# Start-up phase reworked: load order, dense features loaded in two halves, one-hot build and table lookups in half-table steps, later dense layer-1 products

A Trainium2 kernel in raw Bass, reviewed for correctness before it was run.

## The reference

~~~python
import numpy as np
import jax
import jax.numpy as jnp
def _softmax(x, axis=-1):
    return jax.nn.softmax(x, axis=axis)
def _gelu(x):
    return jax.nn.gelu(x, approximate=True)
def _silu(x):
    return jax.nn.silu(x)
def _sigmoid(x):
    return jax.nn.sigmoid(x)
def _layernorm(x, axis=-1, eps=1e-05):
    m = jnp.mean(x, axis=axis, keepdims=True)
    v = jnp.var(x, axis=axis, keepdims=True)
    return (x - m) / jnp.sqrt(v + eps)
def _scatter_add(tgt, idx, src, axis=0):
    return tgt.at[idx].add(src)
def _segment_sum(src, seg, n):
    return jax.ops.segment_sum(src, seg, n)
kernel_name = 'mk_dlrm_tower_d1_rec_r8_282c28'
def setup_inputs(seed: int=0):
    np.random.seed(seed)
    _w = jnp.asarray
    def _rec_inputs():
        import jax
        import jax.numpy as jnp
        _tk = jax.random.key(seed)
        ids = jnp.stack([jax.random.randint(jax.random.fold_in(_tk, 200 + f), (2048,), 0, v, jnp.int32) for f, v in enumerate([1250, 1250, 125000, 1000, 1000, 1000, 12500, 1250, 1000, 1250, 1000, 1000, 1250, 12500, 1250, 12500, 1000, 1250, 1000, 1250, 12500, 1000, 1000, 12500, 1250, 12500])], axis=1)
        tbl_0 = 0.05 * jax.random.normal(jax.random.fold_in(_tk, 500 + 0), (1250, 128), jnp.float32)
        tbl_1 = 0.05 * jax.random.normal(jax.random.fold_in(_tk, 500 + 1), (1250, 128), jnp.float32)
        tbl_2 = 0.05 * jax.random.normal(jax.random.fold_in(_tk, 500 + 2), (125000, 128), jnp.float32)
        tbl_3 = 0.05 * jax.random.normal(jax.random.fold_in(_tk, 500 + 3), (1000, 128), jnp.float32)
        tbl_4 = 0.05 * jax.random.normal(jax.random.fold_in(_tk, 500 + 4), (1000, 128), jnp.float32)
        tbl_5 = 0.05 * jax.random.normal(jax.random.fold_in(_tk, 500 + 5), (1000, 128), jnp.float32)
        tbl_6 = 0.05 * jax.random.normal(jax.random.fold_in(_tk, 500 + 6), (12500, 128), jnp.float32)
        tbl_7 = 0.05 * jax.random.normal(jax.random.fold_in(_tk, 500 + 7), (1250, 128), jnp.float32)
        tbl_8 = 0.05 * jax.random.normal(jax.random.fold_in(_tk, 500 + 8), (1000, 128), jnp.float32)
        tbl_9 = 0.05 * jax.random.normal(jax.random.fold_in(_tk, 500 + 9), (1250, 128), jnp.float32)
        tbl_10 = 0.05 * jax.random.normal(jax.random.fold_in(_tk, 500 + 10), (1000, 128), jnp.float32)
        tbl_11 = 0.05 * jax.random.normal(jax.random.fold_in(_tk, 500 + 11), (1000, 128), jnp.float32)
        tbl_12 = 0.05 * jax.random.normal(jax.random.fold_in(_tk, 500 + 12), (1250, 128), jnp.float32)
        tbl_13 = 0.05 * jax.random.normal(jax.random.fold_in(_tk, 500 + 13), (12500, 128), jnp.float32)
        tbl_14 = 0.05 * jax.random.normal(jax.random.fold_in(_tk, 500 + 14), (1250, 128), jnp.float32)
        tbl_15 = 0.05 * jax.random.normal(jax.random.fold_in(_tk, 500 + 15), (12500, 128), jnp.float32)
        tbl_16 = 0.05 * jax.random.normal(jax.random.fold_in(_tk, 500 + 16), (1000, 128), jnp.float32)
        tbl_17 = 0.05 * jax.random.normal(jax.random.fold_in(_tk, 500 + 17), (1250, 128), jnp.float32)
        tbl_18 = 0.05 * jax.random.normal(jax.random.fold_in(_tk, 500 + 18), (1000, 128), jnp.float32)
        tbl_19 = 0.05 * jax.random.normal(jax.random.fold_in(_tk, 500 + 19), (1250, 128), jnp.float32)
        tbl_20 = 0.05 * jax.random.normal(jax.random.fold_in(_tk, 500 + 20), (12500, 128), jnp.float32)
        tbl_21 = 0.05 * jax.random.normal(jax.random.fold_in(_tk, 500 + 21), (1000, 128), jnp.float32)
        tbl_22 = 0.05 * jax.random.normal(jax.random.fold_in(_tk, 500 + 22), (1000, 128), jnp.float32)
        tbl_23 = 0.05 * jax.random.normal(jax.random.fold_in(_tk, 500 + 23), (12500, 128), jnp.float32)
        tbl_24 = 0.05 * jax.random.normal(jax.random.fold_in(_tk, 500 + 24), (1250, 128), jnp.float32)
        tbl_25 = 0.05 * jax.random.normal(jax.random.fold_in(_tk, 500 + 25), (12500, 128), jnp.float32)
        _rk = jax.random.fold_in(_tk, 7)
        r_dense_features = -0.000292821 + 1.00034 * jax.random.normal(jax.random.fold_in(_rk, 101), (2048, 128), jnp.float32)
        W_top1 = 0.0405887 * jax.random.normal(jax.random.fold_in(_tk, 801), (607, 512), jnp.float32)
        W_top2 = 0.0441942 * jax.random.normal(jax.random.fold_in(_tk, 802), (512, 256), jnp.float32)
        W_top3 = 0.0625 * jax.random.normal(jax.random.fold_in(_tk, 803), (256, 1), jnp.float32)
        b_top1 = jnp.zeros((512,), jnp.float32)
        b_top2 = jnp.zeros((256,), jnp.float32)
        return (r_dense_features, ids, tbl_0, tbl_1, tbl_2, tbl_3, tbl_4, tbl_5, tbl_6, tbl_7, tbl_8, tbl_9, tbl_10, tbl_11, tbl_12, tbl_13, tbl_14, tbl_15, tbl_16, tbl_17, tbl_18, tbl_19, tbl_20, tbl_21, tbl_22, tbl_23, tbl_24, tbl_25, W_top1, b_top1, W_top2, b_top2, W_top3)
    r_dense_features, ids, tbl_0, tbl_1, tbl_2, tbl_3, tbl_4, tbl_5, tbl_6, tbl_7, tbl_8, tbl_9, tbl_10, tbl_11, tbl_12, tbl_13, tbl_14, tbl_15, tbl_16, tbl_17, tbl_18, tbl_19, tbl_20, tbl_21, tbl_22, tbl_23, tbl_24, tbl_25, W_top1, b_top1, W_top2, b_top2, W_top3 = _rec_inputs()
    def _L0_rec_setup():
        import jax, jax.numpy as jnp
        import numpy as np
        F = 26
        _TRIU_I, _TRIU_J = np.triu_indices(F + 1, k=1)
        key = jax.random.key(seed)
        k1, k2 = jax.random.split(key)
        B, D = (4096, 128)
        dense_features = jax.random.normal(k1, (B, D), dtype=jnp.float32)
        sparse_features = jax.random.normal(k2, (B, F, D), dtype=jnp.float32)
        return {'dense_features': dense_features, 'sparse_features': sparse_features}
    _L0_rec_all = _L0_rec_setup()
    _L0_rec_in = {k: v for k, v in _L0_rec_all.items() if k in ()}
    del _L0_rec_all
    return {'r_dense_features': r_dense_features, 'ids': ids, 'tbl_0': tbl_0, 'tbl_1': tbl_1, 'tbl_2': tbl_2, 'tbl_3': tbl_3, 'tbl_4': tbl_4, 'tbl_5': tbl_5, 'tbl_6': tbl_6, 'tbl_7': tbl_7, 'tbl_8': tbl_8, 'tbl_9': tbl_9, 'tbl_10': tbl_10, 'tbl_11': tbl_11, 'tbl_12': tbl_12, 'tbl_13': tbl_13, 'tbl_14': tbl_14, 'tbl_15': tbl_15, 'tbl_16': tbl_16, 'tbl_17': tbl_17, 'tbl_18': tbl_18, 'tbl_19': tbl_19, 'tbl_20': tbl_20, 'tbl_21': tbl_21, 'tbl_22': tbl_22, 'tbl_23': tbl_23, 'tbl_24': tbl_24, 'tbl_25': tbl_25, 'W_top1': W_top1, 'b_top1': b_top1, 'W_top2': W_top2, 'b_top2': b_top2, 'W_top3': W_top3}
def reference(r_dense_features, ids, tbl_0, tbl_1, tbl_2, tbl_3, tbl_4, tbl_5, tbl_6, tbl_7, tbl_8, tbl_9, tbl_10, tbl_11, tbl_12, tbl_13, tbl_14, tbl_15, tbl_16, tbl_17, tbl_18, tbl_19, tbl_20, tbl_21, tbl_22, tbl_23, tbl_24, tbl_25, W_top1, b_top1, W_top2, b_top2, W_top3):
    import jax
    import jax.numpy as jnp
    def _L0_rec_ref(dense_features, sparse_features):
        import jax, jax.numpy as jnp
        import numpy as np
        F = 26
        _TRIU_I, _TRIU_J = np.triu_indices(F + 1, k=1)
        combined = jnp.concatenate([dense_features[:, None, :], sparse_features], axis=1)
        interactions = jnp.einsum('bfd,bgd->bfg', combined, combined)
        interactions_flat = interactions[:, _TRIU_I, _TRIU_J]
        return jnp.concatenate([dense_features, interactions_flat], axis=1)
    e = jnp.stack([tbl_0[ids[:, 0]], tbl_1[ids[:, 1]], tbl_2[ids[:, 2]], tbl_3[ids[:, 3]], tbl_4[ids[:, 4]], tbl_5[ids[:, 5]], tbl_6[ids[:, 6]], tbl_7[ids[:, 7]], tbl_8[ids[:, 8]], tbl_9[ids[:, 9]], tbl_10[ids[:, 10]], tbl_11[ids[:, 11]], tbl_12[ids[:, 12]], tbl_13[ids[:, 13]], tbl_14[ids[:, 14]], tbl_15[ids[:, 15]], tbl_16[ids[:, 16]], tbl_17[ids[:, 17]], tbl_18[ids[:, 18]], tbl_19[ids[:, 19]], tbl_20[ids[:, 20]], tbl_21[ids[:, 21]], tbl_22[ids[:, 22]], tbl_23[ids[:, 23]], tbl_24[ids[:, 24]], tbl_25[ids[:, 25]]], axis=1)
    z = _L0_rec_ref(r_dense_features, e)
    z = z.reshape(z.shape[0], -1)
    h = jnp.concatenate([z, r_dense_features], axis=1)
    h = jnp.maximum(h @ W_top1 + b_top1, 0.0)
    h = jnp.maximum(h @ W_top2 + b_top2, 0.0)
    y = h @ W_top3
    return y
_drawn_inputs = setup_inputs
def setup_inputs(seed=0):
    import zlib
    import numpy as np
    out = dict(_drawn_inputs(seed))
    spreads = {'b_top1': (0.0, 0.1), 'b_top2': (0.0, 0.1)}
    factors = {}
    for name, (base, spread) in spreads.items():
        noise = np.random.default_rng([zlib.crc32(name.encode()), seed]).standard_normal(out[name].shape)
        drawn = base * np.exp(spread * noise) if base else spread * noise
        out[name] = jnp.asarray(drawn.astype(out[name].dtype))
    for name, factor in factors.items():
        out[name] = (out[name] * factor).astype(out[name].dtype)
    return out
~~~

## The kernel before

This version passed the check below.

~~~python
from contextlib import ExitStack
import numpy as np
import concourse.bass as bass
from concourse import mybir
F32 = mybir.dt.float32
F16 = mybir.dt.float16
BF16 = mybir.dt.bfloat16
I16 = mybir.dt.int16
I32 = mybir.dt.int32
ALU = mybir.AluOpType
ACT = mybir.ActivationFunctionType
B, D, NF = 2048, 128, 27
NE = NF - 1
P = 128
TILES = B // P
SLOTS = 32
NJ = NF - 1
Q, G = 4, P // 4
N1, N2 = 512, 256
VOCAB = [1250, 1250, 125000, 1000, 1000, 1000, 12500, 1250, 1000, 1250, 1000, 1000, 1250, 12500, 1250,
         12500, 1000, 1250, 1000, 1250, 12500, 1000, 1000, 12500, 1250, 12500]
VS = 1000
VC = 8
VPAD = VC * P
NHOT = 8
PER_GROUP = 4
LOOKED = [f for f, v in enumerate(VOCAB) if v == VS][:NHOT]
FETCHED = [f for f in range(NE) if f not in LOOKED]
NFETCH = len(FETCHED)
SLOT_FEATURE = [0] + [f + 1 for f in FETCHED] + [f + 1 for f in LOOKED]
NFIRST = 8
def groups_of(t):
    slots = list(range(1, 1 + NFETCH))
    groups = [slots[a:a + PER_GROUP] for a in range(0, NFETCH, PER_GROUP)]
    if t < 2:
        extra = list(range(1 + NFETCH + NFIRST, NF))
        groups += [extra[a:a + PER_GROUP] for a in range(0, len(extra), PER_GROUP)]
    return groups
GROUPS = [(t, slots) for t in range(TILES) for slots in groups_of(t)]
FIRST = [[t for t, _ in GROUPS].index(t) for t in range(TILES)] + [len(GROUPS)]
PLACES = 13
ROWS_AT = [16 * sum(len(s) for _, s in GROUPS[i % PLACES:i + 1:PLACES]) for i in range(len(GROUPS))]
PER_PAIR = [NFIRST] + [NHOT] * (TILES // 2 - 1)
LOOK_AT = [sum(PER_PAIR[:k]) for k in range(TILES // 2 + 1)]
RING = 4
XT = 4
WIDE = 2 * P
HALVES = 2
ROW = P * NF + SLOTS - NF
BG = G // HALVES
RECTS = []
_at = 0
for _s in range(0, NJ, 3):
    _c = min(3, NJ - _s)
    RECTS.append((_s, _c, min(_s + 3, NJ), _at))
    _at += _c * RECTS[-1][2]
PAIRS = _at
KP = -(-PAIRS // P)
K1, K2 = KP + 1, N1 // P
M1, M2 = N1 // P, N2 // P
LOADS = 5
EARLY = 8
WIDE_PART = 512
DENSE_PARTS = [(j, m) for j in range(EARLY * P // WIDE_PART) for m in range(M1)]
BATCHES = [(t, t + 1) for t in range(0, TILES - 2, 2)] + [(TILES - 2,), (TILES - 1,)]
PARTS = [(0, 1), (2, 3)]
def pair_rows():
    rows = np.full(KP * P, -1, np.int64)
    for s, c, r, off in RECTS:
        for a in range(c):
            for i in range(r):
                j = s + a + 1
                if i < j:
                    x, y = sorted((SLOT_FEATURE[i], SLOT_FEATURE[j]))
                    rows[off + a * r + i] = D + x * NF - x * (x + 1) // 2 + y - x - 1
    return rows
def build(nc, dense_t, ids, ids_hot, tables, hot_tables, w1p, w1a, w1b, b1, w2, b2, w3, out):
    with ExitStack() as ctx:
        def sb(name, shape, dt=F32):
            return ctx.enter_context(nc.sbuf_tensor(name, shape, dt))
        def sem(name):
            return ctx.enter_context(nc.semaphore(name))
        ident = sb("ident", [P, P])
        ids_sb = sb("ids_sb", [P, TILES, NE], I32)
        ids_16 = sb("ids_16", [P, 2, NHOT, WIDE], I16)
        row_of = sb("row_of", [P, VC])
        emb = sb("emb", [P, PLACES, PER_GROUP, D])
        parts = sb("parts", [P, NHOT, 3, VC, D], BF16)
        onehot = sb("onehot", [P, RING, VC, WIDE], BF16)
        xt = sb("xt", [P, XT, ROW])
        stage = emb[:, PLACES - 4:PLACES, :, :].rearrange("p (k c) f d -> p k (c f) d", k=2)
        late = sb("late", [P, NJ * SLOTS + KP * WIDE + M2 * WIDE])
        rest = late[:, 0:2 * VC * D].rearrange("p (k c d) -> p k c d", k=2, c=VC)
        turned = late[:, 0:NJ * SLOTS].rearrange("p (j g) -> p j g", j=NJ)
        pairs_t = late[:, NJ * SLOTS:NJ * SLOTS + KP * WIDE].rearrange("p (c s) -> p c s", c=KP)
        h2 = late[:, NJ * SLOTS + KP * WIDE:].rearrange("p (m s) -> p m s", m=M2)
        dense_sb = sb("dense_sb", [P, B])
        pairs = sb("pairs", [P, 2, KP * P])
        h1 = sb("h1", [P, M1, WIDE])
        y_sb = sb("y_sb", [1, 2, WIDE])
        w1_sb = sb("w1_sb", [P, K1, N1])
        w1b_sb = h1[:, 0:N1 // WIDE, :].rearrange("p m s -> p (m s)")
        dense_1 = sb("dense_1", [P, M1, EARLY * P])
        w2_sb = sb("w2_sb", [P, K2, N2])
        w3_sb = sb("w3_sb", [P, M2])
        b1_sb = sb("b1_sb", [P, M1])
        b2_sb = sb("b2_sb", [P, M2])
        p_fetch = ctx.enter_context(nc.psum_tensor("p_fetch", [P, 2, PER_GROUP, P], F32))
        p_hot = ctx.enter_context(nc.psum_tensor("p_hot", [P, 2, 512], F32))
        pgram = ctx.enter_context(nc.psum_tensor("pgram", [P, HALVES, 512], F32))
        pmix = ctx.enter_context(nc.psum_tensor("pmix", [P, 512], F32))
        ph1 = ctx.enter_context(nc.psum_tensor("ph1", [P, 512], F32))
        ppairs = pmix[:, 0:KP * P].rearrange("p (k s) -> p k s", k=KP)
        s_zero = sem("s_zero")
        s_ident = sem("s_ident")
        s_row_of = sem("s_row_of")
        s_pads = sem("s_pads")
        s_ids = [sem("s_ids_first"), sem("s_ids_rest")]
        s_ids_hot = [sem(f"s_ids_hot{k}") for k in range(2)]
        s_dense = sem("s_dense")
        s_weights = sem("s_weights")
        s_w1ab = sem("s_w1ab")
        s_w1 = sem("s_w1")
        s_part_1 = sem("s_part_1")
        s_dense_1 = sem("s_dense_1")
        s_added = sem("s_added")
        s_stage = [sem(f"s_stage{k}") for k in range(2)]
        s_part = [sem(f"s_part{k}") for k in range(3)]
        s_rest = sem("s_rest")
        s_hot = sem("s_hot")
        s_looked = sem("s_looked")
        s_rows = [sem(f"s_rows{k}") for k in range(PLACES)]
        s_turned = sem("s_turned")
        s_x_fetch = sem("s_x_fetch")
        s_x_hot = sem("s_x_hot")
        s_x_dense = sem("s_x_dense")
        s_gram = sem("s_gram")
        s_flip = sem("s_flip")
        s_pick = [sem("s_pick_dve"), sem("s_pick_act")]
        s_pp = sem("s_pp")
        s_pe = sem("s_pe")
        s_l1 = sem("s_l1")
        s_r1 = sem("s_r1")
        s_l2 = sem("s_l2")
        s_r2 = sem("s_r2")
        s_l3 = sem("s_l3")
        s_y = sem("s_y")
        s_out = [sem("s_out0"), sem("s_out1")]
        block = ctx.enter_context(nc.Block())
        def wait(eng, s, value):
            if value > 0:
                eng.wait_ge(s, value)
        def features(t, first, n):
            rows = xt[:, t % XT, 0:P * NF].rearrange("p (g q f) -> p q g f", q=Q, f=NF)
            return rows[:, :, :, first:first + n]
        def pairs_bank(t):
            return ppairs if t < TILES - 1 else p_fetch[:, len(GROUPS) % 2, 0:KP, :]
        last_ph1 = [p_hot[:, 1, 0:P], p_fetch[:, (len(GROUPS) - 1) % 2, 0, :], p_hot[:, 0, 0:P], ph1[:, 0:P]]
        last_ph2 = [pgram[:, m, 0:P] for m in range(M2)]
        def layer1_bank(b, part):
            return p_hot[:, 0, :] if part == 1 and b == len(BATCHES) - 2 else ph1
        def width(b):
            return P * len(BATCHES[b])
        @block.sync
        def _(sp):
            def load_ids_hot(k):
                if k >= 2:
                    sp.wait_ge(s_hot, LOOK_AT[k - 1])
                sp.dma_start(ids_16[:, k % 2, :, :].rearrange("p n s -> p (n s)"),
                             ids_hot[k:k + 1, :].partition_broadcast(P)).then_inc(s_ids_hot[k % 2], 16)
            def load_table(n):
                if n >= 2:
                    sp.wait_ge(s_rest, n - 1)
                sp.dma_start(stage[:, n % 2, :, :],
                             hot_tables[n].rearrange("(p c) d -> p c d", c=VC)).then_inc(s_stage[n % 2], 16)
            def store(b):
                sp.wait_ge(s_y, b + 1)
                first = P * BATCHES[b][0]
                sp.dma_start(out[first:first + width(b), :].rearrange("s o -> o s"),
                             y_sb[:, b % 2, 0:width(b)]).then_inc(s_out[b % 2], 16)
            sp.dma_start(ids_sb[:, 0, :], ids[:, 0, :]).then_inc(s_ids[0], 16)
            load_table(0)
            load_ids_hot(0)
            sp.dma_start(w1_sb[:, KP, :], w1a).then_inc(s_w1ab, 16)
            sp.dma_start(w1b_sb, w1b).then_inc(s_w1ab, 16)
            load_table(1)
            sp.dma_start(dense_sb[:], dense_t).then_inc(s_dense, 16)
            sp.dma_start(ids_sb[:, 1:TILES, :], ids[:, 1:TILES, :]).then_inc(s_ids[1], 16)
            load_table(2)
            load_table(3)
            load_ids_hot(1)
            for n in range(4, NHOT):
                load_table(n)
            loads = [(w1_sb[:, 0:KP, :], w1p.rearrange("(c p) n -> p c n", p=P)),
                     (w2_sb[:], w2.rearrange("(c p) n -> p c n", p=P)),
                     (w3_sb[:], w3), (b1_sb[:], b1), (b2_sb[:], b2)]
            assert len(loads) == LOADS
            for dst, src in loads:
                sp.dma_start(dst, src).then_inc(s_weights, 16)
            for k in range(2, TILES // 2):
                load_ids_hot(k)
                if k >= 4:
                    store(k - 4)
            for b in range(TILES // 2 - 4, len(BATCHES)):
                store(b)
            for k in range(2):
                sp.wait_ge(s_out[k], 16 * len(BATCHES[k::2]))
        @block.gpsimd
        def _(pool):
            pool.memset(ident[:], 0.0).then_inc(s_zero, 1)
            pool.iota(row_of[:], pattern=[[1, VC]], base=0, channel_multiplier=VC,
                      allow_small_or_imprecise_dtypes=True).then_inc(s_row_of, 1)
            pool.wait_ge(s_zero, 1)
            pool.affine_select(out=ident[:], in_=ident[:], compare_op=ALU.not_equal, fill=1.0, base=0,
                               pattern=[[-1, P]], channel_multiplier=1).then_inc(s_ident, 1)
            def gather(i):
                t, slots = GROUPS[i]
                if i >= PLACES:
                    pool.wait_ge(s_turned, i - PLACES + 1)
                if i == PLACES - 4:
                    pool.wait_ge(s_rest, NHOT)
                for n, slot in enumerate(slots):
                    f = SLOT_FEATURE[slot] - 1
                    pool.indirect_dma_start(
                        out=emb[:, i % PLACES, n, :], out_offset=None, in_=tables[f],
                        in_offset=bass.IndirectOffsetOnAxis(ap=ids_sb[:, t, f:f + 1], axis=0),
                    ).then_inc(s_rows[i % PLACES], 16)
            pool.wait_ge(s_ids[0], 16)
            for i in range(FIRST[1]):
                gather(i)
            pool.wait_ge(s_ids[1], 16)
            for i in range(FIRST[1], len(GROUPS)):
                gather(i)
        @block.tensor
        def _(pe):
            def turn(t, g):
                i = FIRST[t] + g
                pe.wait_ge(s_rows[i % PLACES], ROWS_AT[i])
                wait(pe, s_x_fetch, i - 1)
                for n in range(len(GROUPS[i][1])):
                    last = pe.transpose(p_fetch[:, i % 2, n, :], emb[:, i % PLACES, n, :], ident[:])
                last.then_inc(s_turned, 1)
            def look(k, table):
                at = LOOK_AT[k] + table
                wait(pe, s_x_hot, at - 1)
                pe.wait_ge(s_hot, at + 1)
                if k < 2:
                    pe.wait_ge(s_part[2], table + 1)
                for part in range(3):
                    for v in range(VC):
                        last = pe.matmul(p_hot[:, at % 2, 0:WIDE], parts[:, table, part, v, :], onehot[:, at % RING, v, :],
                                         start=(part == 0 and v == 0), stop=(part == 2 and v == VC - 1))
                last.then_inc(s_looked, 1)
            def gram(t, half):
                if half == 0:
                    pe.wait_ge(s_x_fetch, FIRST[t + 1])
                    pe.wait_ge(s_x_hot, LOOK_AT[t // 2 + 1])
                    pe.wait_ge(s_x_dense, t + 1)
                wait(pe, s_flip, HALVES * (t - 1) + half + 1)
                for c in range(BG):
                    for q in range(Q):
                        first = ((half * BG + c) * Q + q) * NF
                        last = pe.matmul(pgram[SLOTS * q:SLOTS * q + SLOTS, half, c * NJ:c * NJ + NJ],
                                         xt[:, t % XT, first:first + SLOTS], xt[:, t % XT, first + 1:first + NF],
                                         start=True, stop=True)
                last.then_inc(s_gram, 1)
            def turn_pairs(t, b):
                for s in s_pick:
                    pe.wait_ge(s, t + 1)
                wait(pe, s_pe, t)
                if t == 0:
                    pe.wait_ge(s_dense_1, len(DENSE_PARTS))
                if t < TILES - 1:
                    wait(pe, s_y, b)
                else:
                    pe.wait_ge(s_x_fetch, len(GROUPS))
                for c in range(KP):
                    last = pe.transpose(pairs_bank(t)[:, c, :], pairs[:, t % 2, bass.ts(c, P)], ident[:])
                last.then_inc(s_pp, 1)
            def dense_part(i):
                j, m = DENSE_PARTS[i]
                if i == 0:
                    pe.wait_ge(s_dense, 16)
                    pe.wait_ge(s_w1, 1)
                wait(pe, s_dense_1, i - 1)
                pe.matmul((ph1, pmix)[i % 2][:, :], w1_sb[:, KP, bass.ts(m, P)],
                          dense_sb[:, WIDE_PART * j:WIDE_PART * (j + 1)], start=True, stop=True).then_inc(s_part_1, 1)
            def layer1(b, part):
                n = width(b)
                chunks = K1 if BATCHES[b][0] >= EARLY else KP
                pe.wait_ge(s_pe, BATCHES[b][-1] + 1)
                if b < len(BATCHES) - 2 or part == 0:
                    wait(pe, s_r1, 2 * b + part)
                else:
                    pe.wait_ge(s_x_hot, LOOK_AT[-1])
                if (b, part) == (0, 0):
                    pe.wait_ge(s_weights, 16 * LOADS)
                    pe.wait_ge(s_dense_1, len(DENSE_PARTS))
                for at, m in enumerate(PARTS[part]):
                    for c in range(chunks):
                        rhs = pairs_t[:, c, 0:n] if c < KP else dense_sb[:, P * BATCHES[b][0]:P * BATCHES[b][0] + n]
                        last = pe.matmul(layer1_bank(b, part)[:, at * n:at * n + n], w1_sb[:, c, bass.ts(m, P)], rhs,
                                         start=(c == 0), stop=(c == chunks - 1))
                last.then_inc(s_l1, 1)
            def layer2(b):
                n = width(b)
                wait(pe, s_y, b)
                for m in range(M2):
                    for c in range(K2):
                        if m == 0 and c % 2 == 0:
                            pe.wait_ge(s_r1, 2 * b + c // 2 + 1)
                        last = pe.matmul(pmix[:, m * n:m * n + n], w2_sb[:, c, bass.ts(m, P)], h1[:, c, 0:n],
                                         start=(c == 0), stop=(c == K2 - 1))
                last.then_inc(s_l2, 1)
            def layer3(b):
                n = width(b)
                pe.wait_ge(s_r2, b + 1)
                for c in range(M2):
                    last = pe.matmul(pmix[0:1, 0:n], w3_sb[:, c:c + 1], h2[:, c, 0:n], start=(c == 0),
                                     stop=(c == M2 - 1))
                last.then_inc(s_l3, 1)
            def last_layer1_dense():
                pe.wait_ge(s_x_fetch, len(GROUPS))
                pe.wait_ge(s_x_hot, LOOK_AT[-1])
                pe.wait_ge(s_r1, 2 * len(BATCHES) - 2)
                for m in range(M1):
                    pe.matmul(last_ph1[m], w1_sb[:, KP, bass.ts(m, P)], dense_sb[:, B - P:B], start=True, stop=False)
            def last_layers():
                b = len(BATCHES) - 1
                pe.wait_ge(s_pe, TILES)
                for m in range(M1):
                    for c in range(KP):
                        last = pe.matmul(last_ph1[m], w1_sb[:, c, bass.ts(m, P)], pairs_t[:, c, 0:P], start=False,
                                         stop=(c == KP - 1))
                    last.then_inc(s_l1, 1)
                for s in s_pick:
                    pe.wait_ge(s, TILES)
                for m in range(M2):
                    for c in range(K2):
                        if m == 0:
                            pe.wait_ge(s_r1, 2 * b + c + 1)
                        last = pe.matmul(last_ph2[m], w2_sb[:, c, bass.ts(m, P)], h1[:, c, 0:P], start=(c == 0),
                                         stop=(c == K2 - 1))
                    last.then_inc(s_l2, 1)
                pe.wait_ge(s_y, b)
                for c in range(M2):
                    pe.wait_ge(s_r2, b + c + 1)
                    last = pe.matmul(pmix[0:1, 0:P], w3_sb[:, c:c + 1], h2[:, c, 0:P], start=(c == 0), stop=(c == M2 - 1))
                last.then_inc(s_l3, 1)
            pe.wait_ge(s_ident, 1)
            for g in range(FIRST[1]):
                if g < NFIRST:
                    look(0, g)
                turn(0, g)
                dense_part(g)
            for table in range(FIRST[1], NFIRST):
                look(0, table)
                dense_part(table)
            pe.wait_ge(s_pads, 3)
            for t in range(1, TILES - 1):
                k = (t + 1) // 2
                if t % 2 == 1:
                    look(k, 0)
                    turn(t, 0)
                    gram(t - 1, 0)
                    look(k, 1)
                    turn(t, 1)
                    gram(t - 1, 1)
                    if t >= 3:
                        layer1((t - 3) // 2, 0)
                    turn(t, 2)
                    look(k, 2)
                    turn(t, 3)
                    if t >= 3:
                        layer1((t - 3) // 2, 1)
                    look(k, 3)
                    for g in range(4, FIRST[t + 1] - FIRST[t]):
                        turn(t, g)
                else:
                    look(k, 4)
                    turn(t, 0)
                    gram(t - 1, 0)
                    look(k, 5)
                    turn(t, 1)
                    if t >= 4:
                        layer2(t // 2 - 2)
                    gram(t - 1, 1)
                    turn(t, 2)
                    if t >= 4:
                        layer3(t // 2 - 2)
                    look(k, 6)
                    turn(t, 3)
                    turn_pairs(t - 2, t // 2 - 1)
                    look(k, 7)
                    turn_pairs(t - 1, t // 2 - 1)
                    turn(t, 4)
            t = TILES - 1
            pair, one, two = len(BATCHES) - 3, len(BATCHES) - 2, len(BATCHES) - 1
            turn(t, 0)
            gram(t - 1, 0)
            gram(t - 1, 1)
            layer1(pair, 0)
            turn(t, 1)
            layer1(pair, 1)
            turn(t, 2)
            layer2(pair)
            turn(t, 3)
            layer3(pair)
            turn_pairs(t - 1, one)
            layer1(one, 0)
            layer1(one, 1)
            layer2(one)
            turn(t, 4)
            gram(t, 0)
            gram(t, 1)
            last_layer1_dense()
            layer3(one)
            turn_pairs(t, two)
            last_layers()
        def pick(eng, copy, t, rects, engine):
            eng.wait_ge(s_flip, HALVES * (t + 1))
            wait(eng, s_pp, t - 1)
            for s, c, r, off in rects:
                last = copy(pairs[:, t % 2, off:off + c * r].rearrange("p (c r) -> p c r", c=c),
                            turned[:, s:s + c, 0:r])
            last.then_inc(s_pick[engine], 1)
        @block.vector
        def _(dve):
            def copy(dst, src):
                return dve.tensor_copy(dst, src)
            def first_rest(n):
                dve.wait_ge(s_part[0], n + 1)
                if n >= 2:
                    dve.wait_ge(s_part[2], n - 1)
                dve.tensor_tensor(rest[:, n % 2, :, :], stage[:, n % 2, :, :],
                                  parts[:, n, 0, :, :], ALU.subtract).then_inc(s_rest, 1)
            def last_part(n):
                dve.wait_ge(s_part[1], n + 1)
                dve.tensor_tensor(parts[:, n, 2, :, :], rest[:, n % 2, :, :],
                                  parts[:, n, 1, :, :], ALU.subtract).then_inc(s_part[2], 1)
            def make_hot(k, table):
                at = LOOK_AT[k] + table
                if table == 0:
                    dve.wait_ge(s_ids_hot[k % 2], 16 * (k // 2 + 1))
                wait(dve, s_looked, at - RING + 1)
                for v in range(VC):
                    last = dve.tensor_scalar(onehot[:, at % RING, v, :], ids_16[:, k % 2, table, :], row_of[:, v:v + 1],
                                             None, ALU.is_equal)
                last.then_inc(s_hot, 1)
            def make_hot_until(at, end):
                for n in range(at, min(end, LOOK_AT[-1])):
                    k = [n < a for a in LOOK_AT].index(True) - 1
                    make_hot(k, n - LOOK_AT[k])
                return max(at, min(end, LOOK_AT[-1]))
            def flip(t):
                dve.wait_ge(s_gram, HALVES * (t + 1))
                for s in s_pick:
                    wait(dve, s, t)
                dve.transpose(turned.rearrange("p j (b c) -> p j b c", b=HALVES),
                              pgram[:, :, 0:BG * NJ].rearrange("p b (c j) -> p j b c", c=BG)).then_inc(s_flip, HALVES)
            def add_dense(b, part):
                dve.wait_ge(s_l1, 2 * b + part + 1)
                both = ph1[:, 0:2 * WIDE].rearrange("p (m s) -> p m s", m=2)
                dve.tensor_tensor(both, both, dense_1[:, PARTS[part][0]:PARTS[part][1] + 1, WIDE * b:WIDE * (b + 1)],
                                  ALU.add).then_inc(s_added, 1)
            def relu2(b):
                n = width(b)
                dve.wait_ge(s_l2, b + 1)
                wait(dve, s_l3, b)
                for m in range(M2):
                    last = dve.tensor_scalar(h2[:, m, 0:n], pmix[:, m * n:m * n + n], b2_sb[:, m:m + 1], 0.0,
                                             ALU.add, ALU.max)
                last.then_inc(s_r2, 1)
            def put_y(b):
                dve.wait_ge(s_l3, b + 1)
                wait(dve, s_out[b % 2], 16 * (b // 2))
                copy(y_sb[:, b % 2, 0:width(b)], pmix[0:1, 0:width(b)]).then_inc(s_y, 1)
            dve.memset(xt[:, :, P * NF:ROW], 0.0).then_inc(s_pads, 1)
            for k in range(2):
                dve.memset(pairs[:, k, PAIRS:KP * P], 0.0).then_inc(s_pads, 1)
            dve.wait_ge(s_row_of, 1)
            first_rest(0)
            dve.wait_ge(s_w1ab, 32)
            dve.tensor_tensor(w1_sb[:, KP, :], w1_sb[:, KP, :], w1b_sb, ALU.add).then_inc(s_w1, 1)
            for n in range(NHOT):
                if n + 1 < NHOT:
                    first_rest(n + 1)
                last_part(n)
                make_hot_until(n, n + 1)
            made = make_hot_until(NHOT, NFIRST + RING)
            dve.wait_ge(s_part[2], NHOT)
            for t in range(1, TILES):
                made = make_hot_until(made, made + 1)
                made = make_hot_until(made, made + 1)
                if t % 2 == 0 and t >= 4:
                    relu2(t // 2 - 2)
                flip(t - 1)
                pick(dve, copy, t - 1, RECTS[0::2], 0)
                if t % 2 == 0 and t >= 4:
                    put_y(t // 2 - 2)
                early = t % 2 == 1 and 3 <= t < EARLY + 3
                if early:
                    add_dense((t - 3) // 2, 0)
                made = make_hot_until(made, made + 1)
                if early:
                    add_dense((t - 3) // 2, 1)
                made = make_hot_until(made, made + 1)
            t = TILES - 1
            pair, one, two = len(BATCHES) - 3, len(BATCHES) - 2, len(BATCHES) - 1
            relu2(pair)
            put_y(pair)
            relu2(one)
            flip(t)
            pick(dve, copy, t, RECTS[0::2], 0)
            put_y(one)
            dve.wait_ge(s_l3, two)
            for m in range(M2):
                dve.wait_ge(s_l2, two + m + 1)
                dve.tensor_scalar(h2[:, m, 0:P], last_ph2[m], b2_sb[:, m:m + 1], 0.0, ALU.add, ALU.max).then_inc(s_r2, 1)
            put_y(two)
        @block.scalar
        def _(act):
            def copy(dst, src):
                return act.activation(dst, src, ACT.Copy)
            def round_table(n):
                act.wait_ge(s_stage[n % 2], 16 * (n // 2 + 1))
                copy(parts[:, n, 0, :, :], stage[:, n % 2, :, :]).then_inc(s_part[0], 1)
            def round_rest(n):
                act.wait_ge(s_rest, n + 1)
                copy(parts[:, n, 1, :, :], rest[:, n % 2, :, :]).then_inc(s_part[1], 1)
            def free_x(t):
                wait(act, s_gram, HALVES * (t - XT + 1))
            def copy_dense(t):
                if t == 0:
                    act.wait_ge(s_dense, 16)
                free_x(t)
                copy(features(t, 0, 1)[:, :, :, 0], dense_sb[:, bass.ts(t, P)].rearrange("p (q g) -> p q g", q=Q)
                     ).then_inc(s_x_dense, 1)
            def copy_fetch(t, g):
                i = FIRST[t] + g
                act.wait_ge(s_turned, i + 1)
                if g == 0:
                    free_x(t)
                slots = GROUPS[i][1]
                copy(features(t, slots[0], len(slots)),
                     p_fetch[:, i % 2, 0:len(slots), :].rearrange("p f (q g) -> p q g f", q=Q)).then_inc(s_x_fetch, 1)
            def copy_hot(k, table):
                at = LOOK_AT[k] + table
                act.wait_ge(s_looked, at + 1)
                if table == 0:
                    free_x(2 * k + 1)
                t = 2 * k % XT
                rows = xt[:, t:t + 2, 0:P * NF].rearrange("p t (g q f) -> p t q g f", q=Q, f=NF)
                copy(rows[:, :, :, :, 1 + NFETCH + table],
                     p_hot[:, at % 2, 0:WIDE].rearrange("p (t q g) -> p t q g", t=2, q=Q)).then_inc(s_x_hot, 1)
            def copy_pairs(t):
                act.wait_ge(s_pp, t + 1)
                b = [t in tiles for tiles in BATCHES].index(True)
                wait(act, s_l1, 2 * b)
                at = P * (t - BATCHES[b][0])
                copy(pairs_t[:, :, at:at + P], pairs_bank(t)).then_inc(s_pe, 1)
            def copy_dense_part(i):
                j, m = DENSE_PARTS[i]
                act.wait_ge(s_part_1, i + 1)
                copy(dense_1[:, m, WIDE_PART * j:WIDE_PART * (j + 1)], (ph1, pmix)[i % 2][:, :]).then_inc(s_dense_1, 1)
            def relu1(b, part):
                n = width(b)
                if BATCHES[b][0] < EARLY:
                    act.wait_ge(s_added, 2 * b + part + 1)
                else:
                    act.wait_ge(s_l1, 2 * b + part + 1)
                wait(act, s_l2, b)
                for at, m in enumerate(PARTS[part]):
                    last = act.activation(h1[:, m, 0:n], layer1_bank(b, part)[:, at * n:at * n + n], ACT.Relu,
                                          bias=b1_sb[:, m:m + 1])
                last.then_inc(s_r1, 1)
            round_table(0)
            for n in range(NHOT):
                if n + 1 < NHOT:
                    round_table(n + 1)
                round_rest(n)
                if n == 2:
                    copy_dense(0)
                if n >= 2:
                    if n - 2 < NFIRST:
                        copy_hot(0, n - 2)
                    if n - 2 < FIRST[1]:
                        copy_fetch(0, n - 2)
                    copy_dense_part(n - 2)
            for table in range(NHOT - 2, NFIRST):
                copy_hot(0, table)
                copy_dense_part(table)
            copy_dense(1)
            for t in range(1, TILES - 1):
                k = (t + 1) // 2
                if t % 2 == 1:
                    copy_hot(k, 0)
                    copy_fetch(t, 0)
                    copy_hot(k, 1)
                    copy_fetch(t, 1)
                    copy_dense(t + 1)
                    pick(act, copy, t - 1, RECTS[1::2], 1)
                    copy_fetch(t, 2)
                    if t >= 3:
                        relu1((t - 3) // 2, 0)
                    copy_hot(k, 2)
                    copy_fetch(t, 3)
                    if t >= 3:
                        relu1((t - 3) // 2, 1)
                    copy_hot(k, 3)
                    for g in range(4, FIRST[t + 1] - FIRST[t]):
                        copy_fetch(t, g)
                else:
                    copy_hot(k, 4)
                    copy_fetch(t, 0)
                    copy_hot(k, 5)
                    copy_fetch(t, 1)
                    copy_dense(t + 1)
                    copy_fetch(t, 2)
                    pick(act, copy, t - 1, RECTS[1::2], 1)
                    copy_hot(k, 6)
                    copy_fetch(t, 3)
                    copy_pairs(t - 2)
                    copy_hot(k, 7)
                    copy_pairs(t - 1)
                    copy_fetch(t, 4)
            t = TILES - 1
            pair, one, two = len(BATCHES) - 3, len(BATCHES) - 2, len(BATCHES) - 1
            copy_fetch(t, 0)
            pick(act, copy, t - 1, RECTS[1::2], 1)
            relu1(pair, 0)
            copy_fetch(t, 1)
            relu1(pair, 1)
            copy_fetch(t, 2)
            copy_fetch(t, 3)
            copy_pairs(t - 1)
            relu1(one, 0)
            relu1(one, 1)
            copy_fetch(t, 4)
            pick(act, copy, t, RECTS[1::2], 1)
            copy_pairs(t)
            act.wait_ge(s_l2, two)
            for m in range(M1):
                act.wait_ge(s_l1, 2 * two + m + 1)
                act.activation(h1[:, m, 0:P], last_ph1[m], ACT.Relu, bias=b1_sb[:, m:m + 1]).then_inc(s_r1, 1)
def kernel(**inputs):
    import concourse.bacc as bacc
    from concourse.bass_utils import run_bass_kernel_spmd
    w1 = np.asarray(inputs["W_top1"])
    rows = pair_rows()
    w1p = np.zeros((KP * P, N1), w1.dtype)
    w1p[rows >= 0] = w1[rows[rows >= 0]]
    ids = np.asarray(inputs["ids"])
    arrays = {
        "dense_t": np.asarray(inputs["r_dense_features"]).T,
        "ids": ids.reshape(TILES, P, NE).transpose(1, 0, 2),
        "ids_hot": ids[:, LOOKED].astype(np.int16).reshape(TILES // 2, WIDE, NHOT).transpose(0, 2, 1)
                   .reshape(TILES // 2, NHOT * WIDE),
        **{f"tbl_{f}": inputs[f"tbl_{f}"] for f in FETCHED},
        **{f"tbl_{f}": np.pad(np.asarray(inputs[f"tbl_{f}"]), ((0, VPAD - VS), (0, 0))) for f in LOOKED},
        "w1p": w1p, "w1a": w1[0:D], "w1b": w1[w1.shape[0] - D:],
        "b1": np.asarray(inputs["b_top1"]).reshape(M1, P).T,
        "w2": inputs["W_top2"], "b2": np.asarray(inputs["b_top2"]).reshape(M2, P).T,
        "w3": np.asarray(inputs["W_top3"]).reshape(M2, P).T,
    }
    arrays = {n: np.ascontiguousarray(a) for n, a in arrays.items()}
    nc = bacc.Bacc("TRN2", target_bir_lowering=False, num_devices=1)
    aps = {n: nc.dram_tensor(n, a.shape, mybir.dt.from_np(a.dtype), kind="ExternalInput").ap()
           for n, a in arrays.items()}
    out = nc.dram_tensor("out", (B, 1), F32, kind="ExternalOutput").ap()
    build(nc, aps["dense_t"], aps["ids"], aps["ids_hot"], {f: aps[f"tbl_{f}"] for f in range(NE)},
          [aps[f"tbl_{f}"] for f in LOOKED], aps["w1p"], aps["w1a"], aps["w1b"], aps["b1"], aps["w2"], aps["b2"],
          aps["w3"], out)
    return run_bass_kernel_spmd(nc, [arrays], core_ids=[0]).results[0]["out"]
~~~

## The change

The change shortens the start of the kernel, where the tensor engine waits for the first table splits and one-hot matrices. Each one-hot is built and signalled in two halves of four chunks, so that a lookup can begin on the first half and on each bf16 part as it becomes ready. Table loads move ahead of less urgent traffic, and the dense features arrive in two 1024-column halves between them. The early dense layer-1 products move two steps later, so they no longer hold up the first lookups.

~~~diff
--- before.py
+++ after.py
@@ -42,8 +42,9 @@
 ROWS_AT = [16 * sum(len(s) for _, s in GROUPS[i % PLACES:i + 1:PLACES]) for i in range(len(GROUPS))]
 PER_PAIR = [NFIRST] + [NHOT] * (TILES // 2 - 1)
 LOOK_AT = [sum(PER_PAIR[:k]) for k in range(TILES // 2 + 1)]
 RING = 4
+VH = VC // 2
 XT = 4
 WIDE = 2 * P
 HALVES = 2
 ROW = P * NF + SLOTS - NF
@@ -164,33 +165,38 @@
         @block.sync
         def _(sp):
             def load_ids_hot(k):
                 if k >= 2:
-                    sp.wait_ge(s_hot, LOOK_AT[k - 1])
+                    sp.wait_ge(s_hot, 2 * LOOK_AT[k - 1])
                 sp.dma_start(ids_16[:, k % 2, :, :].rearrange("p n s -> p (n s)"),
                              ids_hot[k:k + 1, :].partition_broadcast(P)).then_inc(s_ids_hot[k % 2], 16)
             def load_table(n):
                 if n >= 2:
                     sp.wait_ge(s_rest, n - 1)
                 sp.dma_start(stage[:, n % 2, :, :],
                              hot_tables[n].rearrange("(p c) d -> p c d", c=VC)).then_inc(s_stage[n % 2], 16)
+            def load_dense(half):
+                sp.dma_start(dense_sb[:, bass.ts(half, B // 2)], dense_t[:, bass.ts(half, B // 2)]).then_inc(s_dense, 16)
             def store(b):
                 sp.wait_ge(s_y, b + 1)
                 first = P * BATCHES[b][0]
                 sp.dma_start(out[first:first + width(b), :].rearrange("s o -> o s"),
                              y_sb[:, b % 2, 0:width(b)]).then_inc(s_out[b % 2], 16)
             sp.dma_start(ids_sb[:, 0, :], ids[:, 0, :]).then_inc(s_ids[0], 16)
             load_table(0)
             load_ids_hot(0)
+            load_table(1)
             sp.dma_start(w1_sb[:, KP, :], w1a).then_inc(s_w1ab, 16)
             sp.dma_start(w1b_sb, w1b).then_inc(s_w1ab, 16)
-            load_table(1)
-            sp.dma_start(dense_sb[:], dense_t).then_inc(s_dense, 16)
+            load_table(2)
             sp.dma_start(ids_sb[:, 1:TILES, :], ids[:, 1:TILES, :]).then_inc(s_ids[1], 16)
-            load_table(2)
             load_table(3)
+            load_dense(0)
+            load_table(4)
             load_ids_hot(1)
-            for n in range(4, NHOT):
+            load_table(5)
+            load_dense(1)
+            for n in range(6, NHOT):
                 load_table(n)
             loads = [(w1_sb[:, 0:KP, :], w1p.rearrange("(c p) n -> p c n", p=P)),
                      (w2_sb[:], w2.rearrange("(c p) n -> p c n", p=P)),
                      (w3_sb[:], w3), (b1_sb[:], b1), (b2_sb[:], b2)]
@@ -239,19 +245,24 @@
                 wait(pe, s_x_fetch, i - 1)
                 for n in range(len(GROUPS[i][1])):
                     last = pe.transpose(p_fetch[:, i % 2, n, :], emb[:, i % PLACES, n, :], ident[:])
                 last.then_inc(s_turned, 1)
-            def look(k, table):
+            def look(k, table, halves=(0, 1)):
                 at = LOOK_AT[k] + table
-                wait(pe, s_x_hot, at - 1)
-                pe.wait_ge(s_hot, at + 1)
-                if k < 2:
-                    pe.wait_ge(s_part[2], table + 1)
-                for part in range(3):
-                    for v in range(VC):
-                        last = pe.matmul(p_hot[:, at % 2, 0:WIDE], parts[:, table, part, v, :], onehot[:, at % RING, v, :],
-                                         start=(part == 0 and v == 0), stop=(part == 2 and v == VC - 1))
-                last.then_inc(s_looked, 1)
+                for half in halves:
+                    if half == 0:
+                        wait(pe, s_x_hot, at - 1)
+                    if k == 0 or half == 0:
+                        pe.wait_ge(s_hot, 2 * at + 1 + half if k == 0 else 2 * at + 2)
+                    for part in range(3):
+                        if k == 0 and half == 0 or k == 1 and half == 0 and part == 2:
+                            pe.wait_ge(s_part[part], table + 1)
+                        for v in range(half * VH, half * VH + VH):
+                            last = pe.matmul(p_hot[:, at % 2, 0:WIDE], parts[:, table, part, v, :], onehot[:, at % RING, v, :],
+                                             start=(half == 0 and part == 0 and v == 0),
+                                             stop=(half == 1 and part == 2 and v == VC - 1))
+                    if half == 1:
+                        last.then_inc(s_looked, 1)
             def gram(t, half):
                 if half == 0:
                     pe.wait_ge(s_x_fetch, FIRST[t + 1])
                     pe.wait_ge(s_x_hot, LOOK_AT[t // 2 + 1])
@@ -351,12 +362,15 @@
             for g in range(FIRST[1]):
                 if g < NFIRST:
                     look(0, g)
                 turn(0, g)
-                dense_part(g)
+                if g >= 2:
+                    dense_part(g - 2)
             for table in range(FIRST[1], NFIRST):
                 look(0, table)
-                dense_part(table)
+                dense_part(table - 2)
+            for i in range(NFIRST - 2, len(DENSE_PARTS)):
+                dense_part(i)
             pe.wait_ge(s_pads, 3)
             for t in range(1, TILES - 1):
                 k = (t + 1) // 2
                 if t % 2 == 1:
@@ -437,17 +451,19 @@
             def last_part(n):
                 dve.wait_ge(s_part[1], n + 1)
                 dve.tensor_tensor(parts[:, n, 2, :, :], rest[:, n % 2, :, :],
                                   parts[:, n, 1, :, :], ALU.subtract).then_inc(s_part[2], 1)
-            def make_hot(k, table):
+            def make_hot(k, table, halves=(0, 1)):
                 at = LOOK_AT[k] + table
-                if table == 0:
-                    dve.wait_ge(s_ids_hot[k % 2], 16 * (k // 2 + 1))
-                wait(dve, s_looked, at - RING + 1)
-                for v in range(VC):
-                    last = dve.tensor_scalar(onehot[:, at % RING, v, :], ids_16[:, k % 2, table, :], row_of[:, v:v + 1],
-                                             None, ALU.is_equal)
-                last.then_inc(s_hot, 1)
+                if 0 in halves:
+                    if table == 0:
+                        dve.wait_ge(s_ids_hot[k % 2], 16 * (k // 2 + 1))
+                    wait(dve, s_looked, at - RING + 1)
+                for half in halves:
+                    for v in range(half * VH, half * VH + VH):
+                        last = dve.tensor_scalar(onehot[:, at % RING, v, :], ids_16[:, k % 2, table, :], row_of[:, v:v + 1],
+                                                 None, ALU.is_equal)
+                    last.then_inc(s_hot, 1)
             def make_hot_until(at, end):
                 for n in range(at, min(end, LOOK_AT[-1])):
                     k = [n < a for a in LOOK_AT].index(True) - 1
                     make_hot(k, n - LOOK_AT[k])
@@ -478,16 +494,22 @@
             dve.memset(xt[:, :, P * NF:ROW], 0.0).then_inc(s_pads, 1)
             for k in range(2):
                 dve.memset(pairs[:, k, PAIRS:KP * P], 0.0).then_inc(s_pads, 1)
             dve.wait_ge(s_row_of, 1)
-            first_rest(0)
+            for n in range(2):
+                first_rest(n)
+                make_hot(0, n, (0,))
+                last_part(n)
+                make_hot(0, n, (1,))
             dve.wait_ge(s_w1ab, 32)
             dve.tensor_tensor(w1_sb[:, KP, :], w1_sb[:, KP, :], w1b_sb, ALU.add).then_inc(s_w1, 1)
-            for n in range(NHOT):
+            first_rest(2)
+            for n in range(2, NHOT):
                 if n + 1 < NHOT:
                     first_rest(n + 1)
+                make_hot(0, n, (0,))
                 last_part(n)
-                make_hot_until(n, n + 1)
+                make_hot(0, n, (1,))
             made = make_hot_until(NHOT, NFIRST + RING)
             dve.wait_ge(s_part[2], NHOT)
             for t in range(1, TILES):
                 made = make_hot_until(made, made + 1)
@@ -530,10 +552,10 @@
                 copy(parts[:, n, 1, :, :], rest[:, n % 2, :, :]).then_inc(s_part[1], 1)
             def free_x(t):
                 wait(act, s_gram, HALVES * (t - XT + 1))
             def copy_dense(t):
-                if t == 0:
-                    act.wait_ge(s_dense, 16)
+                if t % (TILES // 2) == 0:
+                    act.wait_ge(s_dense, 16 if t == 0 else 32)
                 free_x(t)
                 copy(features(t, 0, 1)[:, :, :, 0], dense_sb[:, bass.ts(t, P)].rearrange("p (q g) -> p q g", q=Q)
                      ).then_inc(s_x_dense, 1)
             def copy_fetch(t, g):
@@ -573,24 +595,29 @@
                 for at, m in enumerate(PARTS[part]):
                     last = act.activation(h1[:, m, 0:n], layer1_bank(b, part)[:, at * n:at * n + n], ACT.Relu,
                                           bias=b1_sb[:, m:m + 1])
                 last.then_inc(s_r1, 1)
-            round_table(0)
-            for n in range(NHOT):
+            for n in range(2):
+                round_table(n)
+                round_rest(n)
+            round_table(2)
+            for n in range(2, NHOT):
                 if n + 1 < NHOT:
                     round_table(n + 1)
                 round_rest(n)
                 if n == 2:
                     copy_dense(0)
-                if n >= 2:
-                    if n - 2 < NFIRST:
-                        copy_hot(0, n - 2)
-                    if n - 2 < FIRST[1]:
-                        copy_fetch(0, n - 2)
-                    copy_dense_part(n - 2)
+                g = n - 2
+                copy_hot(0, g)
+                if g < FIRST[1]:
+                    copy_fetch(0, g)
+                if g >= 2:
+                    copy_dense_part(g - 2)
             for table in range(NHOT - 2, NFIRST):
                 copy_hot(0, table)
-                copy_dense_part(table)
+                copy_dense_part(table - 2)
+            for i in range(NFIRST - 2, len(DENSE_PARTS)):
+                copy_dense_part(i)
             copy_dense(1)
             for t in range(1, TILES - 1):
                 k = (t + 1) // 2
                 if t % 2 == 1:
~~~

## The check

The check is the build for the chip, then a run in the instruction-level simulator with its race detector on. The run must end, and the outputs must be finite and agree with the reference within bounds. The ways it can end:

A. it passes
B. a data race: two accesses to the same memory (SBUF, PSUM or DRAM) that nothing orders, a PSUM bank conflict among them
C. a semaphore race: a wait that different increments can meet, or an increment or clear that is not ordered with a wait and can change what the wait sees
D. deadlock or hang: instructions wait on each other for ever, whether the build finds the cycle, the simulator stops, or the run times out
E. NaN or inf turns up in an output or on the way
F. wrong values: finite, but they differ from the reference by more than the check allows
G. a read of memory that was never written or still holds another tile's data, or an access out of bounds
H. the build refuses the kernel: no space, an operand or instruction that the hardware rules do not allow, or a check of the builder such as low-precision accumulation
I. the chip stops the program with an error

## The review, before the run

**`s_dense` (least trusted).** Before, one DMA raised `s_dense` to 16. Now `load_dense(0)` and `load_dense(1)` each add 16 to the same semaphore.

Two waits ask for a partial count. `dense_part(0)` has `pe.wait_ge(s_dense, 16)`, and `copy_dense(0)` has `act.wait_ge(s_dense, 16 if t == 0 else 32)`. Both mean "half 0 has landed". That holds only if half 1 cannot increment before half 0 is complete, or before the waits have passed.

- Between the two loads, SP waits `s_rest >= 3` (table 4) and `s_rest >= 4` (table 5).
- `s_rest >= 4` is `first_rest(3)`. It needs `s_part[0] >= 4` (`round_table(3)`) and `s_part[2] >= 2`.
- On ACT, `round_table(3)` runs before `copy_dense(0)`. On PE, `dense_part(0)` comes after `look(0, 2)` and `turn(0, 2)`. Neither wait precedes `first_rest(3)`.
- Table 3 is issued before `load_dense(0)`, so its landing says nothing about half 0.

Half 1 can therefore be issued while half 0 is in flight and before either wait has passed. Sharing the SP queue does not help. The Trainium skill's DMA page says completion is not FIFO per issuing engine, and that two in-flight DMAs on one semaphore can satisfy a wait meant for the first. A count of 16 can mix increments from both halves.

The rest of the kernel avoids this shape. `s_ids` is split in two. `s_stage`, `s_ids_hot` and `s_out` alternate, and each reuse follows a wait on the earlier load. `s_w1ab` and `s_weights` are waited on only for their totals.

**Second dense half.** `copy_dense(8)` waits for 32, the total. PE's later reads of columns 1024 and up follow it through `s_pe` and ACT program order. `DENSE_PARTS` reads only columns 0 to 1023. Safe apart from the partial wait.

**`s_hot`.** Every table now adds 2. `look` waits `2*at+1` and `2*at+2` for pair 0, and `2*at+2` afterwards. `load_ids_hot` waits `2 * LOOK_AT[k - 1]`. The counts agree.

**`onehot` ring.** The first half waits `s_looked >= at - 3`. The second half follows on the same engine. `s_looked` rises once, after half 1. Safe.

**`parts`.** In pair 0, the first half waits on `s_part[0]`, `s_part[1]` and `s_part[2]` before the matching matmuls. Half 1 and later pairs inherit those waits. Safe.

**`p_hot` accumulation.** `start` is set only at half 0, part 0, v 0, and `stop` only at the final matmul. No other group touches that bank in between. `s_x_hot >= at - 1` protects bank reuse. All 24 products are still summed.

**`rest` and `stage`.** `first_rest(n)` still waits `s_part[2] >= n - 1`. `load_table(n)` waits `s_rest >= n - 1`, which implies that ACT has also read the slot. The gather at `PLACES - 4` still waits for `s_rest >= NHOT`.

**Dense products.** PE issues parts 0–2 at g = 2–4, 3–5 at tables 5–7, then 6 and 7. ACT copies all eight in the same order. `dense_part(2)` waits for `copy_dense_part(0)`, which runs after `copy_fetch(0, 2)` and needs only earlier PE work. `turn_pairs(0)` still waits for all eight.

**Deadlock.** Table 2 needs `first_rest(0)`, and table 3 needs `first_rest(1)`. The w1 loads and `ids_hot` 0 are issued before SP's first wait. ACT's `copy_dense(0)` needs half 0, issued after `s_rest >= 2`. `make_hot(0, 7)` needs four lookups, and tables 8–11 need up to eight. No cycle was found.

**Shapes and numerics.** The half loads are plain [128, 1024] slices. Only the order of fp32 accumulation changes. No uninitialised read was found.

Chances: A 0.19, B 0.04, C 0.71, D 0.02, E 0.005, F 0.01, G 0.015, H 0.005, I 0.005.

Forecast: C.

## The result

The version failed with a semaphore race.

~~~text
SemaphoreRace: SP (I-69) increments semaphore 108:s_dense from 16 to 32 and is not ordered after Activation (I-6645)'s wait for it >= 16, which can be met by SP (I-63) (incremented it to 16) and also by this update: on hardware the wait may pass after either.
~~~

## The repair

A later version passed the same check. Against the failing version:

~~~diff
--- before.py
+++ after.py
@@ -118,7 +118,7 @@
         s_pads = sem("s_pads")
         s_ids = [sem("s_ids_first"), sem("s_ids_rest")]
         s_ids_hot = [sem(f"s_ids_hot{k}") for k in range(2)]
-        s_dense = sem("s_dense")
+        s_dense = [sem("s_dense_first"), sem("s_dense_rest")]
         s_weights = sem("s_weights")
         s_w1ab = sem("s_w1ab")
         s_w1 = sem("s_w1")
@@ -175,7 +175,7 @@
                 sp.dma_start(stage[:, n % 2, :, :],
                              hot_tables[n].rearrange("(p c) d -> p c d", c=VC)).then_inc(s_stage[n % 2], 16)
             def load_dense(half):
-                sp.dma_start(dense_sb[:, bass.ts(half, B // 2)], dense_t[:, bass.ts(half, B // 2)]).then_inc(s_dense, 16)
+                sp.dma_start(dense_sb[:, bass.ts(half, B // 2)], dense_t[:, bass.ts(half, B // 2)]).then_inc(s_dense[half], 16)
             def store(b):
                 sp.wait_ge(s_y, b + 1)
                 first = P * BATCHES[b][0]
@@ -291,7 +291,7 @@
             def dense_part(i):
                 j, m = DENSE_PARTS[i]
                 if i == 0:
-                    pe.wait_ge(s_dense, 16)
+                    pe.wait_ge(s_dense[0], 16)
                     pe.wait_ge(s_w1, 1)
                 wait(pe, s_dense_1, i - 1)
                 pe.matmul((ph1, pmix)[i % 2][:, :], w1_sb[:, KP, bass.ts(m, P)],
@@ -554,7 +554,7 @@
                 wait(act, s_gram, HALVES * (t - XT + 1))
             def copy_dense(t):
                 if t % (TILES // 2) == 0:
-                    act.wait_ge(s_dense, 16 if t == 0 else 32)
+                    act.wait_ge(s_dense[2 * t // TILES], 16)
                 free_x(t)
                 copy(features(t, 0, 1)[:, :, :, 0], dense_sb[:, bass.ts(t, P)].rearrange("p (q g) -> p q g", q=Q)
                      ).then_inc(s_x_dense, 1)
~~~

## Why

The fault is in `load_dense(half)`. Both half loads end in `.then_inc(s_dense, 16)`, while two consumers wait for a partial count. These are `act.wait_ge(s_dense, 16 if t == 0 else 32)` at t = 0 and `pe.wait_ge(s_dense, 16)` in `dense_part(0)`. In the earlier kernel one DMA loaded all of `dense_sb`, so 16 was the total and had one meaning.

Only two instructions increment `s_dense`. SP (I-63), which takes it to 16, is therefore `load_dense(0)`, and SP (I-69), from 16 to 32, is `load_dense(1)`. Activation waits on `s_dense` only in `copy_dense`, and only t = 0 asks for 16. So I-6645 is the wait in `copy_dense(0)`.

The message needs I-69 not to be ordered after that wait. After `load_dense(0)`, SP runs these steps:

1. `load_table(4)` waits for `s_rest >= 3`.
2. `load_ids_hot(1)` has no wait.
3. `load_table(5)` waits for `s_rest >= 4`.
4. `load_dense(1)` is issued.

The fourth `s_rest` increment is `first_rest(3)`. It needs `s_part[0] >= 4`, which `round_table(3)` gives, and `s_part[2] >= 2`, which `last_part(1)` gives. On Activation, in the trip n = 2, `round_table(3)` comes before `round_rest(2)` and `copy_dense(0)`. SP can therefore reach `load_dense(1)` before Activation has passed its wait.

Tables 2 and 3 were issued before the first dense half, so their landing proves nothing about it. The wait for 16 may be met while the second half is also incrementing, which is what the message says.

PE's wait has the same form and comes even later. `look(0, 2)` needs `s_hot >= 6`. The increment to 6 is the second half of the one-hot for table 2, which DVE builds after `first_rest(3)`. The run reports one race, so it does not show whether the checker would also have listed this wait.

The repair makes `s_dense` a list of two semaphores, and each half increments its own through `.then_inc(s_dense[half], 16)`. PE waits for `s_dense[0]` at 16. Activation waits for `s_dense[2 * t // TILES]` at 16, which gives index 0 at t = 0 and index 1 at t = 8. Each semaphore now has one DMA and is waited on only at its total.

This cures the fault rather than hiding it, because no increment from the other half can reach the wait. `copy_dense(8)` may drop the total of 32, because tiles 8 and up read only columns of half 1, and Activation already waited for half 0 at t = 0. All four hunks serve this one cure: the list needs the new increment and both new waits.

The half-table steps in `look` and `make_hot`, the doubled `s_hot` counts, the reordered table loads and the delayed `dense_part` calls are the same in the failing version and in the repaired one that passed. None of them needed a repair. The load order does set how early `load_dense(1)` can be issued, but it did not have to change.

The evidence does not settle whether the failing run would have produced wrong values.

## On a chip

It could do harm: both halves are 128-partition loads, so a count of 16 can come from fast DMA engines that finished both halves while a slow engine has not finished half 0, and `copy_dense(0)` or `dense_part(0)` could then read values that have not landed. This rests on the Trainium skill's page on DMA bandwidth and descriptors, which reports stale partitions on trn2 when two DMAs in flight share a semaphore. How often it would happen with this kernel's timing is not run.

## The review in hindsight

The review named the cause and the letter. The deciding step was to treat 16 as a partial count and then ask what stops `load_dense(1)` from being issued before the wait has passed. It followed `s_rest >= 4` back through `first_rest(3)` to `round_table(3)`, and saw that on ACT "`round_table(3)` runs before `copy_dense(0)`".

It also closed the tempting excuse that the table waits in between prove that half 0 landed: "Table 3 is issued before `load_dense(0)`, so its landing says nothing about half 0." Comparing with `s_ids`, `s_stage` and `s_weights` helped, since the kernel elsewhere splits semaphores, orders reuse behind a wait, or waits only for totals.

The review put the PE wait on the same footing as the ACT wait. The message confirms only the ACT one, and the repair changed both. No real flaw shows in the deciding argument.

## What to carry to other kernels

When one DMA is split into several, look again at every wait on its semaphore: a value that was the total may have become a partial count. A partial count is sound only if the later DMA's issue is ordered after that wait has passed, or after the earlier DMA is known to have landed. Being later in the same queue is not enough, and waits on other loads count only if their chain reaches the wait or the landing in question. Otherwise give each DMA in flight its own semaphore and wait for its full count, as the repair does.
